# A change to a kernel

A Trainium2 kernel in Tile for eight cores. Each change is traced through the code before it is run; then its result is given, and at the end why.

## The inputs

From the reference program:

~~~python
kernel_name = 'mk_metaformer_d1_conv_nchw256_r2_8085ef'
_drawn_inputs = setup_float32
def setup_float32(seed: int=0):
    np.random.seed(seed)
    _w = jnp.asarray
    def _rec_inputs():
        import jax
        import jax.numpy as jnp
        _gk = jax.random.key(0)
        x = -0.0005153 + 1.001 * jax.random.normal(jax.random.fold_in(_gk, 1), (4, 128, 56, 56), jnp.float32)
        return x
    x = _rec_inputs()
    def _L0_conv_setup():
        import jax, jax.numpy as jnp
        import numpy as np
        B, C, G, K, S, P, R = (4, 128, 16, 7, 1, 3, 4)
        H = W = 56
        key = jax.random.key(0)
        k1, k2, k3 = jax.random.split(key, 3)
        x = jax.random.normal(k1, (B, C, H, W), jnp.float32)
        reduce_w = jax.random.normal(k2, (C // R, C), jnp.float32) * 0.05
        reduce_b = jnp.zeros((C // R,), jnp.float32)
        span_w = jax.random.normal(k3, (K * K * G, C // R), jnp.float32) * 0.05
        span_b = jnp.zeros((K * K * G,), jnp.float32)
        return {'x': x, 'reduce_w': reduce_w, 'reduce_b': reduce_b, 'span_w': span_w, 'span_b': span_b}
    _L0_conv_all = _L0_conv_setup()
    _L0_conv_in = {k: v for k, v in _L0_conv_all.items() if k in ('reduce_w', 'reduce_b', 'span_w', 'span_b')}
    del _L0_conv_all
    def _L0_ffn_setup():
        import jax, jax.numpy as jnp
        import numpy as np
        N_EXPERTS = 8
        TOP_K = 2
        key = jax.random.key(0)
        ks = jax.random.split(key, 5)
        B, T, C, E, H = (8, 1024, 128, 8, 341)
        scale = 1.0 / np.sqrt(C)
        return {'x': jax.random.normal(ks[0], (B, T, C), dtype=jnp.float32), 'router_w': jax.random.normal(ks[1], (E, C), dtype=jnp.float32) * scale, 'w1': jax.random.normal(ks[2], (E, H, C), dtype=jnp.float32) * scale, 'w2': jax.random.normal(ks[3], (E, C, H), dtype=jnp.float32) * (1.0 / np.sqrt(H)), 'w3': jax.random.normal(ks[4], (E, H, C), dtype=jnp.float32) * scale}
    _L0_ffn_all = _L0_ffn_setup()
    _L0_ffn_in = {k: v for k, v in _L0_ffn_all.items() if k in ('router_w', 'w1', 'w2', 'w3')}
    del _L0_ffn_all
    return {'x': x, 'L0_conv_reduce_w': _L0_conv_in['reduce_w'], 'L0_conv_reduce_b': _L0_conv_in['reduce_b'], 'L0_conv_span_w': _L0_conv_in['span_w'], 'L0_conv_span_b': _L0_conv_in['span_b'], 'L0_ffn_router_w': _L0_ffn_in['router_w'], 'L0_ffn_w1': _L0_ffn_in['w1'], 'L0_ffn_w2': _L0_ffn_in['w2'], 'L0_ffn_w3': _L0_ffn_in['w3']}
def setup_float32(seed=0):
    import zlib
    import numpy as np
    out = dict(_drawn_inputs(seed))
    spreads = {'L0_conv_reduce_b': (0.0, 0.1), 'L0_conv_span_b': (0.0, 0.1)}
    factors = {}
    for name, (base, spread) in spreads.items():
        noise = np.random.default_rng([zlib.crc32(name.encode()), seed]).standard_normal(out[name].shape)
        drawn = base * np.exp(spread * noise) if base else spread * noise
        out[name] = jnp.asarray(drawn.astype(out[name].dtype))
    for name, factor in factors.items():
        out[name] = (out[name] * factor).astype(out[name].dtype)
    return out
def setup_inputs():
    return {k: jnp.asarray(v).astype(jnp.bfloat16) for k, v in setup_float32(0).items()}
~~~

## The kernel

This version passes the check below.

~~~python
from contextlib import ExitStack
import concourse.bass as bass
from concourse import mybir
from concourse.kernels.custom_comms.operand import get_peer_info
from concourse.libnrt import ArmIdentity
DT = mybir.dt
AF = mybir.ActivationFunctionType
ALU = mybir.AluOpType
AX = mybir.AxisListType
BF, F32, F16 = DT.bfloat16, DT.float32, DT.float16
C, W, NE, HH = 128, 56, 8, 341
HC = 114
TOK = 784
CAP = 288
NS = NE * CAP
GC = 768
YP = 786
GA = 5
NA, NB = GA * CAP, (NE - GA) * CAP
MAGIC = 12582912.0
NT, TP = 7, 112
def input_shard_spec():
    return {"x": (("core_a", "core_b"), None, None, None)}
def kernel(tc, ins, outs):
    nc = tc.nc
    x = ins["x"]
    rw, rb = ins["L0_conv_reduce_w"], ins["L0_conv_reduce_b"]
    sw, sbias = ins["L0_conv_span_w"], ins["L0_conv_span_b"]
    wr, w1, w2, w3 = (ins["L0_ffn_" + n] for n in ("router_w", "w1", "w2", "w3"))
    out = outs[0]
    EN = mybir.EngineType
    T = {"P": 0.0, "A": 0.0, "D": 0.0, "G": 0.0}
    ready, used, banks = {}, {}, []
    def cost(key, op, n, out, quad):
        if key == "P":
            return max(25.0, n / 1.8) / (4 if quad else 1)
        if key == "A":
            return n / 1.2 + 60
        if key == "D":
            return (n / 1.85 if out.dtype == F16 and n > 300 else n / 0.96) + 70
        if n == NT:
            return 1460
        return n * 1.39 + 90 if op == "indirect_copy" else n / 0.6 + 100
    def track(key, op, a, k):
        if op not in ("matmul", "transpose", "activation", "memset", "reciprocal", "scalar_tensor_tensor", "tensor_copy",
                      "tensor_reduce", "tensor_scalar", "tensor_tensor", "indirect_copy"):
            return
        o = k.get("out", a[0])
        i = [v for v in list(a) + list(k.values()) if isinstance(v, bass.AP) and v is not o]
        n = o.free_size() if key == "P" else max([o.free_size()] + [v.free_size() for v in i if key == "D"])
        t = max([T[key], used.get("slot " + o.name, 0.0)] + [ready.get(v.name, 0.0) for v in i])
        T[key] = t + cost(key, op, n, o, "tile_position" in k and o.partition_size() == 32)
        ready[o.name] = T[key] + 110
        for v in [o] + i:
            used[v.name] = max(used.get(v.name, 0.0), T[key])
    class Timed:
        def __init__(self, eng, key):
            self.eng, self.key = eng, key
        def __getattr__(self, op):
            f = getattr(self.eng, op)
            if not callable(f):
                return f
            def call(*a, **k):
                track(self.key, op, a, k)
                return f(*a, **k)
            return call
    class NC:
        vector, scalar, tensor, gpsimd = Timed(nc.vector, "D"), Timed(nc.scalar, "A"), Timed(nc.tensor, "P"), Timed(nc.gpsimd, "G")
        sync = nc.sync
    def evac(o, i, cols, eng=None):
        if eng is None:
            t = ready.get(i.name, 0.0)
            eng = "A" if max(T["A"], t) + cols / 1.2 + 60 <= max(T["D"], t) + cols / 0.96 + 70 else "D"
        if eng == "A":
            NC.scalar.activation(o, i, AF.Copy)
        else:
            NC.vector.tensor_copy(o, i)
    def when(d):
        d = d() if callable(d) else d
        return 1e9 if d is None else d if isinstance(d, float) else ready.get(d[:].name, 0.0)
    def sched(*streams):
        live = list(streams)
        while live:
            best = None
            for g, bonus in live:
                key, deps = want.get(id(g)) or ("P", ())
                now = max(T["P"], T["A"], T["D"])
                if key == "P":
                    now = max(T["P"], now - 600)
                t = max(0.0, max([when(d) for d in deps] or [0.0]) - now - bonus)
                if best is None or t < best[0]:
                    best = t, g, bonus
            g = best[1]
            v = next(g, "end")
            if v == "end":
                live.remove(best[1:])
            else:
                want[id(g)] = (v[0], v[1:]) if v else None
    want = {}
    def merge(a, b, na=1, nb=1):
        live = [a, b]
        while live[0] is not None or live[1] is not None:
            for i, n in ((0, na), (1, nb)):
                for _ in range(n):
                    if live[i] is not None and next(live[i], "end") == "end":
                        live[i] = None
    def limit(g, n):
        for _ in range(n):
            yield next(g)
    def chain(*gens):
        for g in gens:
            yield from g
    def merge_gen(a, b):
        live = [a, b]
        while live:
            for g in list(live):
                if next(g, "end") == "end":
                    live.remove(g)
            yield
    def run(g):
        for _ in g:
            pass
    with ExitStack() as es:
        cst = es.enter_context(tc.tile_pool(name="cst", bufs=1))
        wk = es.enter_context(tc.tile_pool(name="wk", bufs=2))
        psp = es.enter_context(tc.tile_pool(name="psp", bufs=8, space=bass.MemoryType.PSUM))
        def pst(shape, dtype=F32, name="ps"):
            t = psp.tile(shape, dtype, name=name, tag="ps")
            banks.append(t[:].name)
            if len(banks) > 8:
                used["slot " + banks[-1]] = used.get(banks[-9], 0.0) + 110
            return t
        order = lambda: tc.manual_schedule(engines={EN.PE, EN.Activation, EN.DVE, EN.Pool, EN.SP})
        xb = cst.tile([128, 34, W], BF, name="xb")
        idn = cst.tile([128, 128], BF, name="idn")
        eps6 = cst.tile([128, 1], F32, name="eps6")
        cen = cst.tile([128, 128], BF, name="cen")
        onesm = cst.tile([128, 128], BF, name="onesm")
        rwn = cst.tile([32, 128], BF, name="rwn")
        spn = cst.tile([98, 8, 33], BF, name="spn")
        sbn = cst.tile([8, 98], BF, name="sbn")
        hrow = cst.tile([1, 33], BF, name="hrow")
        rwT = cst.tile([128, 128], BF, name="rwT")
        wrn = cst.tile([8, 128], BF, name="wrn")
        w1n = cst.tile([HC, NE, 3, 128], BF, name="w1n", tag="s0")
        w3n = cst.tile([HC, NE, 3, 128], BF, name="w3n", tag="s1")
        w2n = cst.tile([128, NE, HH], BF, name="w2n", tag="s2")
        xn = cst.tile([128, 34, W], BF, name="xn")
        xw = cst.tile([128, 6, 34, 16], BF, name="xw", tag="s4")
        spd = [cst.tile([128, 8, 160], BF, name=f"spd{o}") for o in range(2)]
        def startup():
            nc.scalar.preload_act_table_set("natural_log_exp_and_others")
            pid = nc.sync.partition_id()
            hb = pid & 1
            NC.vector.memset(xb[:, 0:3, :], 0.0)
            NC.vector.memset(xb[:, 31:34, :], 0.0)
            nc.sync.dma_start(out=xb[:, bass.ds(3 - hb * 3, 31), :], in_=x[0, :, bass.ds(hb * 25, 31), :])
            NC.gpsimd.memset(idn[:], 0.0)
            nc.gpsimd.affine_select(out=idn[:], in_=idn[:], pattern=[[-1, 128]], compare_op=ALU.not_equal, fill=1.0, base=0, channel_multiplier=1)
            NC.vector.memset(eps6[:], 1e-6)
            NC.vector.tensor_scalar(cen[:], idn[:], -1.0 / 128, None, op0=ALU.add)
            NC.vector.memset(onesm[:], 1.0 / 128)
            swv = sw[:, :].rearrange("(k p) r -> p k r", p=98)
            nc.scalar.dma_start(out=spn[:, :, 0:32], in_=swv)
            nc.scalar.dma_start(out=rwn[:], in_=rw[:, :])
            nc.scalar.dma_start(out=sbn[:], in_=sbias[:].rearrange("(k n) -> k n", k=8))
            nc.scalar.dma_start(out=hrow[:, 0:32], in_=rb[:].rearrange("(o n) -> o n", o=1))
            nc.scalar.dma_start(out=wrn[:], in_=wr[:, :])
            NC.vector.memset(hrow[:, 32:33], 1.0)
            NC.vector.memset(rwT[:], 0.0)
            for k in range(3):
                n = min(HC, HH - k * HC)
                nc.sync.dma_start(out=w1n[0:n, :, k, :], in_=w1[:, k * HC:k * HC + n, :].rearrange("e h c -> h e c"))
                nc.sync.dma_start(out=w3n[0:n, :, k, :], in_=w3[:, k * HC:k * HC + n, :].rearrange("e h c -> h e c"))
            nc.sync.dma_start(out=w2n[:], in_=w2[:, :, :].rearrange("e c h -> c e h"))
            NC.vector.memset(xw[:, 0, :, 0:3], 0.0)
            NC.vector.memset(xw[:, 5, :, 9:16], 0.0)
            for t in spd:
                NC.gpsimd.memset(t[:], 0.0)
        mhalf = cst.tile([TP, NT], F32, name="mhalf")
        NC.vector.memset(mhalf[:], -0.5)
        e4 = cst.tile([128, 4, 128], BF, name="e4")
        ce4 = cst.tile([128, 4, 128], BF, name="ce4")
        rs = cst.tile([128, 4], F32, name="rs")
        wrT = cst.tile([128, 8], BF, name="wrT")
        hbias = cst.tile([128, 1], F32, name="hbias")
        def table():
            nc.scalar.preload_act_table_set("silu_and_others")
            yield
        def masks():
            pt = pst([128, 8], BF)
            NC.tensor.transpose(pt[:], wrn[:], idn[0:8, 0:8])
            NC.vector.tensor_copy(wrT[:], pt[:])
            NC.vector.memset(e4[:], 0.0)
            yield
            for g in range(4):
                v = lambda t: t.rearrange("p (j g e) -> p g j e", g=4, e=8)[:, g]
                NC.vector.tensor_copy(v(e4[:, g, :]), v(idn[:]))
            yield
            NC.vector.tensor_reduce(rs[:], e4[:], axis=AX.X, op=ALU.add)
            NC.vector.tensor_scalar(rs[:], rs[:], 1.0 / 128, None, op0=ALU.mult)
            yield
            for g in range(4):
                NC.vector.tensor_scalar(ce4[:, g, :], e4[:, g, :], rs[:, g:g + 1], None, op0=ALU.subtract)
            yield
        K = {}
        def band(shape, dtype, pattern, fills, name, fill0=0.0):
            t = cst.tile(shape, dtype, name=name)
            NC.gpsimd.memset(t[:], fill0)
            for base, cm, op, fill in fills:
                nc.gpsimd.affine_select(out=t[:], in_=t[:], pattern=pattern, compare_op=op, fill=fill, base=base, channel_multiplier=cm)
            K[name] = t
        def routing_consts():
            for t in every:
                NC.gpsimd.memset(t[:], 0.0)
                yield
            band([TP, TP], BF, [[1, TP]], [(0, -1, ALU.is_gt, 0.0)], "ltri", 1.0)
            K["ones1"] = cst.tile([TP, TP], BF, name="ones1")
            NC.gpsimd.memset(K["ones1"][:], 1.0)
            yield
            K["eoff"] = cst.tile([1, NT, NE], BF, name="eoff")
            for e in range(NE):
                NC.gpsimd.memset(K["eoff"][:, :, e:e + 1], float(e * CAP - 1024))
            K["tie"] = cst.tile([TP, NE], F32, name="tie")
            for e in range(NE):
                NC.gpsimd.memset(K["tie"][:, e:e + 1], 1.0 + e * 2.0 ** -20)
            yield
            io = cst.tile([TP, 144, 2 * NT], DT.int32, name="io", tag="s3")
            nc.gpsimd.iota(io[:], pattern=[[1, 144], [0, 2 * NT]], base=0, channel_multiplier=0)
            yield
            K["ia"] = cst.tile([TP, 144, 2 * NT], F16, name="ia")
            NC.gpsimd.tensor_copy(K["ia"][:], io[:])
            yield
            K["ib"] = cst.tile([TP, 32, 2 * NT], F16, name="ib")
            NC.gpsimd.tensor_scalar(K["ib"][:], K["ia"][:, 0:32, :], -1024.0, None, op0=ALU.add)
            tki = cst.tile([TP, 2, NT], DT.int32, name="tki")
            nc.gpsimd.iota(tki[:], pattern=[[0, 2], [TP, NT]], base=0, channel_multiplier=1)
            K["tk"] = cst.tile([TP, 2 * NT], F16, name="tk")
            NC.gpsimd.tensor_copy(K["tk"][:], tki[:].rearrange("p a b -> p (a b)"))
            yield
            band([128, 8, 16], F16, [[0, 8], [-1, 16]], [(-32 * k, 1, ALU.not_equal, 1.0) for k in range(4)], "rep")
            yield
            band([TP, 8, 16], F16, [[0, 8], [-1, 16]], [(-16 * k, 1, ALU.not_equal, 1.0) for k in range(7)], "b16")
            yield
            band([TP, NT], F32, [[-16, NT]], [(0, 1, ALU.is_ge, 0.0)], "m7", 1.0)
            nc.gpsimd.affine_select(out=K["m7"][:], in_=K["m7"][:], pattern=[[16, NT]], compare_op=ALU.is_ge, fill=0.0, base=15, channel_multiplier=-1)
            yield
        def conv_weights():
            yield
            pt = pst([128, 32], BF)
            NC.tensor.transpose(pt[:], rwn[:], idn[0:32, 0:32])
            NC.vector.tensor_copy(rwT[:, 0:32], pt[:])
            NC.vector.memset(hbias[:], 0.0)
            ph = pst([33, 1])
            NC.tensor.matmul(ph[:], lhsT=hrow[:], rhs=idn[0:1, 0:1], start=True, stop=True)
            NC.vector.tensor_copy(hbias[0:33], ph[:])
            yield
            pt = pst([98, 8], BF)
            NC.tensor.transpose(pt[:], sbn[:], idn[0:8, 0:8])
            NC.vector.tensor_copy(spn[:, :, 32], pt[:])
            yield
            pt = pst([33, 8, 98], BF)
            for k in range(8):
                NC.tensor.transpose(pt[:, k, :], spn[:, k, :], idn[0:98, 0:98])
            for b, o in ((0, 0), (1, 49)):
                dst = spd[b][0:33, :, 32:144].rearrange("p k (y q) -> p k y q", q=16)[:, :, :, 0:7]
                for kk in range(8):
                    NC.vector.tensor_copy(dst[:, kk], pt[:, kk, o:o + 49].rearrange("p (y q) -> p y q", q=7))
                    if kk % 4 == 3:
                        yield
        def ln(r0, r1):
            n = (r1 - r0) * W
            xc = pst([128, 7 * W])
            NC.tensor.matmul(xc[:, 0:n], lhsT=cen[:], rhs=xb[:, r0:r1, :].rearrange("p a b -> p (a b)"), start=True, stop=True)
            sq = wk.tile([128, 7 * W], BF, name="sq")
            NC.scalar.activation(sq[:, 0:n], xc[:, 0:n], AF.Square)
            yield
            va = pst([128, 7 * W])
            NC.tensor.matmul(va[:, 0:n], lhsT=onesm[:], rhs=sq[:, 0:n], start=True, stop=True)
            lg = wk.tile([128, 7 * W], F32, name="ln")
            NC.scalar.activation(lg[:, 0:n], va[:, 0:n], AF.Ln, bias=eps6[:, 0:1])
            NC.scalar.activation(lg[:, 0:n], lg[:, 0:n], AF.Exp, scale=-0.5)
            yield
            xnf = xn[:, r0:r1, :].rearrange("p a b -> p (a b)")
            NC.vector.tensor_tensor(xnf, in0=xc[:, 0:n], in1=lg[:, 0:n], op=ALU.mult)
            NC.gpsimd.tensor_copy(xw[:, 0, r0:r1, 3:16], xn[:, r0:r1, 0:13])
            for tx in range(1, 5):
                (nc.vector if tx < 3 else nc.gpsimd).tensor_copy(xw[:, tx, r0:r1, :], xn[:, r0:r1, 10 * tx - 3:10 * tx + 13])
            NC.gpsimd.tensor_copy(xw[:, 5, r0:r1, 0:9], xn[:, r0:r1, 47:56])
            yield
        w1T = cst.tile([128, NE, 3, HC], BF, name="w1T")
        w3T = cst.tile([128, NE, 3, HC], BF, name="w3T")
        w2T = cst.tile([HC, NE, 3, 128], BF, name="w2T")
        def weight_prep():
            for e in range(NE):
                for wn, wT in ((w1n, w1T), (w3n, w3T)):
                    pt = pst([128, 3, HC], BF)
                    for k in range(3):
                        n = min(HC, HH - k * HC)
                        NC.tensor.transpose(pt[:, k, 0:n], wn[0:n, e, k, :], idn[0:n, 0:n])
                    evac(wT[:, e].rearrange("p a b -> p (a b)")[:, 0:HH], pt[:].rearrange("p a b -> p (a b)")[:, 0:HH], HH)
                    yield
                pt = pst([HC, 3, 128], BF)
                for k in range(3):
                    n = min(HC, HH - k * HC)
                    NC.tensor.transpose(pt[0:n, k, :], w2n[:, e, k * HC:k * HC + n], idn[:])
                evac(w2T[0:HC, e, 0:2, :], pt[0:HC, 0:2, :], 256)
                evac(w2T[0:HC - 1, e, 2, :], pt[0:HC - 1, 2, :], 128)
                yield
        hs = {}
        def reduce_h(hf):
            r0 = 14 * hf
            h = hs[hf] = wk.tile([128, 14, 60], BF, name="h")
            NC.gpsimd.memset(h[:, :, 56:60], 0.0)
            for k in range(2):
                ph = pst([128, 7 * W])
                NC.tensor.matmul(ph[:], lhsT=rwT[:], rhs=xn[:, r0 + 3 + 7 * k:r0 + 10 + 7 * k, :].rearrange("p a b -> p (a b)"), start=True, stop=True)
                NC.scalar.activation(h[:, 7 * k:7 * k + 7, 0:W], ph[:].rearrange("p (a b) -> p a b", b=W), AF.Identity, bias=hbias[:, 0:1])
                yield
        cv = {}
        def conv_b(hf):
            r0 = 14 * hf
            h = hs[hf]
            xt = wk.tile([128, 42, 128], BF, name="xt", tag="xt", bufs=1)
            B4 = [wk.tile([128, 4, 20, 42], BF, name="B", bufs=4) for _ in range(4)]
            cv[hf] = xt, B4
            def windows(i):
                t0, t1 = 8 * i, min(42, 8 * i + 8)
                pt = pst([128, 8, 128], BF)
                for t in range(t0, t1):
                    tx, ty = t // 7, t % 7
                    NC.tensor.transpose(pt[:, t - t0, :], xw[:, tx, r0 + 2 * ty:r0 + 2 * ty + 8, :].rearrange("p a b -> p (a b)"), idn[:])
                evac(xt[:, t0:t1, :], pt[:, 0:t1 - t0, :], (t1 - t0) * 128)
            for gp in range(8):
                for dy in range(2):
                    pb = [pst([128, 10, 42]) for _ in range(2)]
                    for dx in range(10):
                        for o in range(2):
                            st = 16 + (1 - dy) * 16 - dx
                            rhs = h[:, dy:14:2, dx:60:10].rearrange("p y t -> p t y")
                            NC.tensor.matmul(pb[o][:, dx, :], lhsT=spd[o][:, gp, st:st + 128], rhs=rhs, start=True, stop=True)
                    for o in range(2):
                        evac(B4[gp // 2][:, 2 * (gp % 2) + o, 10 * dy:10 * dy + 10, :], pb[o][:], 420)
                    yield
                if 1 <= gp < 7:
                    windows(gp - 1)
                    yield
        def conv_u(hf):
            xt, B4 = cv[hf]
            yield "P", B4[3]
            ur = wk.tile([128, 7, 8, W], BF, name="ur", bufs=1)
            cv[hf] = ur
            for ty in range(7):
                pu = pst([128, 8, 60])
                for tx in range(6):
                    t = tx * 7 + ty
                    nd = 10 if tx < 5 else 6
                    for j in range(4):
                        rhs = B4[j][:, :, :, t].rearrange("p g (y d) -> p (g y) d", y=2)[:, :, 0:nd]
                        NC.tensor.matmul(pu[32 * j:32 * j + 32, :, 10 * tx:10 * tx + nd], lhsT=xt[:, t, 32 * j:32 * j + 32], rhs=rhs, start=True, stop=True, tile_position=(0, 32 * j))
                evac(ur[:, ty], pu[:, :, 0:W], 448)
                yield
        def conv_e(hf, res):
            r0, ur = 14 * hf, cv[hf]
            yield "P", ur
            for msk, ident in ((ce4, cen), (e4, idn)):
                parts = []
                res.append(parts)
                for y0, y1 in ((0, 4), (4, 7)):
                    n = (y1 - y0) * 112
                    p = pst([128, 448])
                    for g in range(4):
                        NC.tensor.matmul(p[:, 0:n], lhsT=msk[:, g, :], rhs=ur[:, y0:y1, 2 * g:2 * g + 2, :].rearrange("p a b w -> p a (b w)"), start=(g == 0), stop=False)
                    NC.tensor.matmul(p[:, 0:n], lhsT=ident[:], rhs=xb[:, r0 + 3 + 2 * y0:r0 + 3 + 2 * y1, :].rearrange("p a b -> p (a b)"), start=False, stop=True)
                    parts.append((y0 * 112, n, p))
                    yield
        flat = lambda t: t.rearrange("p a b -> p (a b)")
        flat2 = lambda t: t.rearrange("p j a b -> p j (a b)")
        bc = lambda t: t.unsqueeze(2).to_broadcast([TP, NT, NE])
        def front(hf, res, F):
            part = lambda q, i: lambda: res[q][i][2] if len(res) > q and len(res[q]) > i else None
            ones1 = K["ones1"]
            yield "A", part(0, 0)
            sq = wk.tile([128, TOK], BF, name="sq2")
            hi = F["hi"] = wk.tile([128, TOK], BF, name="hi")
            lo = wk.tile([128, TOK], BF, name="lo")
            for i in range(2):
                o, n, p = res[0][i]
                evac(hi[:, o:o + n], p[:, 0:n], n)
                NC.scalar.activation(sq[:, o:o + n], p[:, 0:n], AF.Square)
                yield "D", hi
                NC.vector.tensor_tensor(lo[:, o:o + n], in0=p[:, 0:n], in1=hi[:, o:o + n], op=ALU.subtract)
                if i == 0:
                    yield "A", part(0, 1)
            yield "P", sq
            pv = pst([TP, NT])
            for k in range(NT):
                s = slice(k * TP, k * TP + TP)
                NC.tensor.matmul(pv[:, k:k + 1], lhsT=sq[:, s], rhs=onesm[:, 0:1], start=True, stop=True)
            yield "D", pv
            ve = wk.tile([TP, NT], F32, name="ve")
            NC.vector.tensor_scalar(ve[:], pv[:], 1e-5, None, op0=ALU.add)
            rstd = wk.tile([TP, NT], F32, name="rstd")
            NC.gpsimd.tensor_tensor(rstd[:], in0=ve[:], in1=mhalf[:], op=ALU.pow)
            rstb = F["rstb"] = wk.tile([TP, NT], BF, name="rstb")
            NC.gpsimd.tensor_copy(rstb[:], rstd[:])
            yield "P", lo
            pl = pst([TP, NT, NE])
            for k in range(NT):
                s = slice(k * TP, k * TP + TP)
                NC.tensor.matmul(pl[:, k, :], lhsT=hi[:, s], rhs=wrT[:], start=True, stop=False)
                NC.tensor.matmul(pl[:, k, :], lhsT=lo[:, s], rhs=wrT[:], start=False, stop=True)
            yield "D", pl
            m1 = wk.tile([TP, NT], F32, name="m1")
            NC.vector.tensor_reduce(m1[:], pl[:], axis=AX.X, op=ALU.max)
            yield "D", m1
            d = wk.tile([TP, NT, NE], F32, name="d")
            NC.vector.tensor_tensor(d[:], in0=pl[:], in1=bc(m1[:]), op=ALU.subtract)
            yield "D", d, rstd
            NC.vector.tensor_tensor(d[:], in0=d[:], in1=bc(rstd[:]), op=ALU.mult)
            yield "D", d
            dp = wk.tile([TP, NT, NE], F32, name="dp")
            NC.vector.scalar_tensor_tensor(dp[:], in0=d[:], scalar=1.0, in1=K["tie"][:].unsqueeze(1).to_broadcast([TP, NT, NE]), op0=ALU.subtract, op1=ALU.mult)
            th = F["th"] = wk.tile([TP, NT, NE], F32, name="th")
            NC.scalar.activation(th[:], d[:], AF.Tanh, scale=0.5)
            yield "D", dp
            NC.vector.tensor_reduce(m1[:], dp[:], axis=AX.X, op=ALU.max)
            yield "D", m1
            k1 = F["k1"] = wk.tile([TP, 2, NT, NE], F32, name="k12")
            NC.vector.tensor_tensor(k1[:, 0], in0=dp[:], in1=bc(m1[:]), op=ALU.is_equal)
            yield "D", k1
            d2 = wk.tile([TP, NT, NE], F32, name="d2")
            NC.vector.scalar_tensor_tensor(d2[:], in0=k1[:, 0], scalar=-1e30, in1=dp[:], op0=ALU.mult, op1=ALU.add)
            yield "D", d2
            m2 = wk.tile([TP, NT], F32, name="m2")
            NC.vector.tensor_reduce(m2[:], d2[:], axis=AX.X, op=ALU.max)
            yield "D", m2
            sel = wk.tile([TP, NT, NE], BF, name="sel")
            NC.vector.tensor_tensor(sel[:], in0=dp[:], in1=bc(m2[:]), op=ALU.is_ge)
            F["sel"] = sel
            yield "P", sel
            pp = pst([TP, NT, NE])
            ppf, self_ = flat(pp[:]), flat(sel[:])
            NC.tensor.matmul(ppf, lhsT=K["ltri"][:], rhs=self_, start=True, stop=False)
            NC.tensor.matmul(ppf, lhsT=ones1[0:1, :], rhs=flat(K["eoff"][:]), start=False, stop=False)
            for k in range(1, NT):
                NC.tensor.matmul(ppf[:, k * NE:], lhsT=ones1[:], rhs=self_[:, 0:(NT - k) * NE], start=False, stop=(k == NT - 1))
            NC.vector.tensor_tensor(k1[:, 1], in0=sel[:], in1=k1[:, 0], op=ALU.subtract)
            F["k12"] = k1
            yield "D", pp, k1
            sp_ = wk.tile([TP, 2, NT, NE], F32, name="sp_")
            NC.vector.tensor_tensor(flat2(sp_[:]), in0=ppf.unsqueeze(1).to_broadcast([TP, 2, NT * NE]), in1=flat2(k1[:]), op=ALU.mult)
            yield "D", sp_
            s12 = wk.tile([TP, 2 * NT], F32, name="s12")
            NC.vector.tensor_reduce(s12[:], sp_[:].rearrange("p j a b -> p (j a) b"), axis=AX.X, op=ALU.add)
            F["s12"] = s12
            yield "D", s12
            sa = wk.tile([TP, 2 * NT], F32, name="sa")
            NC.vector.tensor_scalar(sa[:], s12[:], -7.5, 1.0 / 16, op0=ALU.add, op1=ALU.mult)
            yield "D", sa
            NC.vector.tensor_scalar(sa[:], sa[:], MAGIC, None, op0=ALU.add)
            yield "D", sa
            sa16 = wk.tile([TP, 2 * NT], F16, name="sa16")
            NC.vector.tensor_scalar(sa16[:], sa[:], MAGIC - 64.0, None, op0=ALU.subtract)
            yield "D", sa16
            sb16 = wk.tile([TP, 2 * NT], F16, name="sb16")
            NC.vector.scalar_tensor_tensor(sb16[:], in0=sa16[:], scalar=-16.0, in1=s12[:], op0=ALU.mult, op1=ALU.add)
            oa = wk.tile([TP, 144, 2 * NT], F16, name="oa", bufs=1)
            NC.vector.tensor_tensor(oa[:], in0=K["ia"][:], in1=sa16[:].unsqueeze(1).to_broadcast([TP, 144, 2 * NT]), op=ALU.is_equal)
            ob = wk.tile([TP, 32, 2 * NT], F16, name="ob")
            NC.vector.tensor_tensor(ob[:], in0=K["ib"][:], in1=sb16[:].unsqueeze(1).to_broadcast([TP, 32, 2 * NT]), op=ALU.is_equal)
            yield "D", ob
            NC.vector.tensor_tensor(ob[:], in0=ob[:], in1=K["tk"][:].unsqueeze(1).to_broadcast([TP, 32, 2 * NT]), op=ALU.mult)
            yield "P", ob
            pi = pst([128, 144])
            for j in range(2 * NT):
                c = j % 4
                NC.tensor.matmul(pi[32 * c:32 * c + 32, :], lhsT=ob[:, :, j], rhs=oa[:, :, j], start=(j < 4), stop=(j >= 2 * NT - 4), tile_position=(0, 32 * c))
            yield "D", pi
            ix16 = wk.tile([128, 144], F16, name="ix16")
            NC.vector.tensor_copy(ix16[:], pi[:])
            yield "P", ix16
            pr = pst([128, 144])
            NC.tensor.matmul(pr[:], lhsT=flat(K["rep"][:]), rhs=ix16[:], start=True, stop=True)
            yield "D", pr, lambda: F.get("tn")
            tn = F["tn"]
            gix = F["gix"] = wk.tile([128, 144], DT.uint16, name="gix")
            NC.vector.tensor_scalar(gix[:], pr[:], float(TOK - 1), None, op0=ALU.min)
            xg = cst.tile([128, NS], BF, name=f"xg{hf}", tag=f"s{hf}")
            for k in range(3):
                NC.gpsimd.indirect_copy(xg[:, k * GC:(k + 1) * GC], tn[:], gix[:, k * 48:k * 48 + 48], i_know_this_is_slow=True)
                if k == 0:
                    F["xg0"] = T["G"] + 110.0
            F["xg"] = xg
        def side(hf, res, F):
            part = lambda q, i: lambda: res[q][i][2] if len(res) > q and len(res[q]) > i else None
            two = lambda t: flat(t).unsqueeze(1).to_broadcast([TP, 2, NT * NE])
            get = lambda n: lambda: F.get(n)
            yield "A", part(1, 0)
            yix = wk.tile([128, 2, 2, 50], DT.uint16, name="yix")
            NC.gpsimd.memset(yix[:], 0)
            t_bf = F["t_bf"] = wk.tile([128, TOK], BF, name="t_bf")
            for i in range(2):
                o, n, p = res[1][i]
                evac(t_bf[:, o:o + n], p[:, 0:n], n)
                if i == 0:
                    yield "A", part(1, 1)
            yield "P", get("rstb")
            pb = [pst([128, 4, TP]) for _ in range(2)]
            for k in range(NT):
                NC.tensor.matmul(pb[k // 4][:, k % 4, :], lhsT=F["rstb"][:, k:k + 1].to_broadcast([TP, 128]), rhs=idn[0:TP, 0:TP], start=True, stop=True)
            yield "D", pb[0]
            hi = F["hi"]
            tn = wk.tile([128, TOK], BF, name="tn")
            NC.vector.tensor_tensor(tn[:, 0:448], in0=hi[:, 0:448], in1=flat(pb[0][:]), op=ALU.mult)
            yield "D", pb[1]
            NC.vector.tensor_tensor(tn[:, 448:784], in0=hi[:, 448:784], in1=flat(pb[1][:, 0:3, :]), op=ALU.mult)
            F["tn"] = tn
            yield "D", get("th")
            th = F["th"]
            den = wk.tile([TP, NT, NE], F32, name="den")
            NC.vector.tensor_scalar(den[:], th[:], -1.0, 1.0, op0=ALU.mult, op1=ALU.add)
            yield "D", den
            NC.vector.reciprocal(den[:], den[:])
            yield "D", den
            ex = wk.tile([TP, NT, NE], F32, name="ex")
            NC.vector.scalar_tensor_tensor(ex[:], in0=th[:], scalar=1.0, in1=den[:], op0=ALU.add, op1=ALU.mult)
            yield "P", get("sel")
            pc = pst([TP, NE])
            for k in range(NT):
                NC.tensor.matmul(pc[:], lhsT=K["ones1"][:], rhs=F["sel"][:, k, :], start=(k == 0), stop=(k == NT - 1))
            yield "D", ex
            z = wk.tile([TP, NT], F32, name="z")
            NC.vector.tensor_reduce(z[:], ex[:], axis=AX.X, op=ALU.add)
            yield "D", pc
            NC.vector.tensor_reduce(F["mxc"][:, hf:hf + 1], pc[:], axis=AX.X, op=ALU.max)
            yield "D", get("k12")
            ge = wk.tile([TP, 2, NT, NE], F32, name="ge")
            NC.vector.tensor_tensor(flat2(ge[:]), in0=two(ex[:]), in1=flat2(F["k12"][:]), op=ALU.mult)
            ok = wk.tile([TP, 2], F32, name="ok")
            NC.vector.tensor_scalar(ok[:, 0:1], F["mxc"][:, hf:hf + 1], float(CAP), None, op0=ALU.is_le)
            NC.vector.tensor_scalar(ok[:, 1:2], F["mxc"][:, hf:hf + 1], float(CAP), None, op0=ALU.is_gt)
            yield "D", get("s12")
            r12 = wk.tile([TP, 2 * NT, NT], F16, name="r12")
            NC.vector.scalar_tensor_tensor(r12[:], in0=F["s12"][:].unsqueeze(2).to_broadcast([TP, 2 * NT, NT]), scalar=float(NS - 1 - 1024), in1=K["m7"][:].unsqueeze(1).to_broadcast([TP, 2 * NT, NT]), op0=ALU.min, op1=ALU.mult)
            yield "D", ge
            g12 = wk.tile([TP, 2, NT], F32, name="g12")
            NC.vector.tensor_reduce(g12[:], ge[:], axis=AX.X, op=ALU.add)
            yield "D", g12
            gs = wk.tile([TP, NT], F32, name="gs")
            NC.vector.tensor_tensor(gs[:], in0=g12[:, 0], in1=g12[:, 1], op=ALU.add)
            yield "D", gs
            NC.vector.scalar_tensor_tensor(gs[:], in0=z[:], scalar=1e-9, in1=gs[:], op0=ALU.mult, op1=ALU.add)
            yield "D", gs
            NC.vector.reciprocal(gs[:], gs[:])
            yield "P", r12, get("xg")
            pq = pst([128, 2, 49])
            NC.tensor.matmul(flat(pq[:]), lhsT=flat(K["b16"][:]), rhs=flat(r12[:]), start=True, stop=True)
            yield "D", gs
            gb = wk.tile([TP, 2, NT], BF, name="gb")
            NC.vector.scalar_tensor_tensor(gb[:], in0=g12[:], scalar=ok[:, 0:1], in1=gs[:].unsqueeze(1).to_broadcast([TP, 2, NT]), op0=ALU.mult, op1=ALU.mult)
            yield "D", pq
            NC.vector.tensor_scalar(yix[:, 0, :, 0:49], pq[:], 1024.0, float(NA), op0=ALU.add, op1=ALU.min)
            NC.vector.tensor_scalar(yix[:, 1, :, 0:49], pq[:], 1024.0 - NA + 1, 0.0, op0=ALU.add, op1=ALU.max)
            F["yix"] = yix
            F["ge"], F["gs"], F["ok"] = ge, gs, ok
            F["gb"] = gb
        def ffn(hf, F):
            yield "P", lambda: F.get("xg0")
            xg = F["xg"]
            ya_, yb_ = F["ya"] = cst.tile([128, NA + 1], BF, name=f"ya{hf}"), cst.tile([128, NB + 1], BF, name=f"yb{hf}")
            NC.vector.memset(ya_[:, NA:NA + 1], 0.0)
            NC.vector.memset(yb_[:, 0:1], 0.0)
            F["yg"] = {}
            F["gbc"] = gbc = cst.tile([128, 2, TOK], BF, name=f"gbc{hf}", tag=("s2", "s3")[hf])
            todo = []
            pys = {}
            def second(e, k, hh):
                m = min(HC, HH - k * HC)
                if k == 0:
                    pys[e] = pst([128, CAP])
                NC.tensor.matmul(pys[e][:], lhsT=w2T[0:m, e, k, :], rhs=hh[0:m], start=(k == 0), stop=(k == 2))
                if k == 2:
                    dst = ya_[:, e * CAP:e * CAP + CAP] if e < GA else yb_[:, 1 + (e - GA) * CAP:1 + (e - GA) * CAP + CAP]
                    evac(dst, pys.pop(e)[:], CAP)
                    if e in (GA - 1, NE - 1):
                        gather(e // GA if e < NE - 1 else 1)
            def gather(g):
                for j in range(2):
                    yg = cst.tile([128, YP], BF, name=f"yg{g}{j}")
                    NC.gpsimd.indirect_copy(yg[:], (ya_, yb_)[g][:], F["yix"][:, g, j, :], i_know_this_is_slow=True)
                    F["yg"][g, j] = yg
            for e in range(NE):
                se = slice(e * CAP, e * CAP + CAP)
                for k in range(3):
                    if e == 1 and k == 0:
                        yield "P", lambda: F.get("gb")
                    gb = F.get("gb")
                    m = min(HC, HH - k * HC)
                    p1 = pst([HC, CAP])
                    p3 = pst([HC, CAP])
                    NC.tensor.matmul(p1[0:m], lhsT=w1T[:, e, k, 0:m], rhs=xg[:, se], start=True, stop=True)
                    NC.tensor.matmul(p3[0:m], lhsT=w3T[:, e, k, 0:m], rhs=xg[:, se], start=True, stop=True)
                    sl = wk.tile([HC, CAP], BF, name="sl", bufs=3)
                    NC.scalar.activation(sl[0:m], p1[0:m], AF.Silu)
                    hh = wk.tile([HC, CAP], BF, name="hh", bufs=5)
                    NC.vector.tensor_tensor(hh[0:m], in0=sl[0:m], in1=p3[0:m], op=ALU.mult)
                    todo.append((e, k, hh))
                    if len(todo) > 3:
                        second(*todo.pop(0))
                    if e in (1, 2) and k < 2:
                        j, (k0, k1_) = e - 1, ((0, 4), (4, 7))[k]
                        p = pst([128, 4, TP])
                        for kk in range(k0, k1_):
                            NC.tensor.matmul(p[:, kk - k0, :], lhsT=gb[:, j, kk:kk + 1].to_broadcast([TP, 128]), rhs=idn[0:TP, 0:TP], start=True, stop=True)
                        n = (k1_ - k0) * TP
                        evac(gbc[:, j, k0 * TP:k1_ * TP], p[:, 0:k1_ - k0, :].rearrange("p a b -> p (a b)"), n)
                    yield
            while todo:
                second(*todo.pop(0))
                yield
        def combine(hf, F, o_sb, lag):
            po = [pst([128, 392]) for _ in range(2)]
            for i in range(2):
                NC.tensor.matmul(po[i][:], lhsT=idn[:], rhs=F["t_bf"][:, 392 * i:392 * i + 392], start=True, stop=False)
            for g, j in ((0, 0), (0, 1), (1, 0), (1, 1)):
                yg = F["yg"][g, j]
                ym = wk.tile([128, TOK], BF, name="ym")
                NC.vector.tensor_tensor(ym[:], in0=yg[:, 0:TOK], in1=F["gbc"][:, j, :], op=ALU.mult)
                for _ in range(lag):
                    yield
                for i in range(2):
                    NC.tensor.matmul(po[i][:], lhsT=idn[:], rhs=ym[:, 392 * i:392 * i + 392], start=False, stop=(g == 1 and j == 1))
            NC.scalar.activation(o_sb[:, 0:392], po[0][:], AF.Copy)
            NC.vector.tensor_copy(o_sb[:, 392:784], po[1][:])
        def ffn_dense():
            acc = cst.tile([128, 2, TOK], F32, name="acc", tag="s4")
            tmp = wk.tile([128, 3, 448], BF, name="tmp", tag="xt", bufs=1)
            tg, sl, hh = (tmp[:, i] for i in range(3))
            nc.vector.memset(acc[:], 0.0)
            for f in F:
                ge1 = wk.tile([TP, NT, NE], F32, name="ge1")
                nc.vector.tensor_tensor(ge1[:], in0=f["ge"][:, 0], in1=f["ge"][:, 1], op=ALU.add)
                nc.vector.tensor_tensor(ge1[:], in0=ge1[:], in1=bc(f["gs"][:]), op=ALU.mult)
                f["gt"] = wk.tile([TP, NT, NE], BF, name="gt")
                nc.vector.tensor_scalar(f["gt"][:], ge1[:], f["ok"][:, 1:2], None, op0=ALU.mult)
            pg, py = pst([128, 4, TP]), pst([128, 448])
            p1, p3 = pst([HC, 448]), pst([HC, 448])
            with tc.For_i(0, NE, 1) as e:
                we = bass.ds(e, 1)
                for hf in range(2):
                    tn, gt = F[hf]["tn"], F[hf]["gt"]
                    for k0, k1_ in ((0, 4), (4, 7)):
                        n = (k1_ - k0) * TP
                        s = slice(k0 * TP, k1_ * TP)
                        for k in range(k0, k1_):
                            nc.tensor.matmul(pg[:, k - k0, :], lhsT=gt[:, k, we].to_broadcast([TP, 128]), rhs=idn[0:TP, 0:TP], start=True, stop=True)
                        nc.vector.tensor_tensor(tg[:, 0:n], in0=tn[:, s], in1=pg[:].rearrange("p a b -> p (a b)")[:, 0:n], op=ALU.mult)
                        for k in range(3):
                            m = min(HC, HH - k * HC)
                            nc.tensor.matmul(p1[0:m, 0:n], lhsT=w1T[:, we, k, 0:m], rhs=tn[:, s], start=True, stop=True)
                            nc.tensor.matmul(p3[0:m, 0:n], lhsT=w3T[:, we, k, 0:m], rhs=tg[:, 0:n], start=True, stop=True)
                            nc.scalar.activation(sl[0:m, 0:n], p1[0:m, 0:n], AF.Silu)
                            nc.vector.tensor_tensor(hh[0:m, 0:n], in0=sl[0:m, 0:n], in1=p3[0:m, 0:n], op=ALU.mult)
                            nc.tensor.matmul(py[:, 0:n], lhsT=w2T[0:m, we, k, :], rhs=hh[0:m, 0:n], start=(k == 0), stop=(k == 2))
                        nc.vector.tensor_tensor(acc[:, hf, s], in0=acc[:, hf, s], in1=py[:, 0:n], op=ALU.add)
            for hf in range(2):
                t_bf = F[hf]["t_bf"]
                nc.vector.tensor_tensor(t_bf[:], in0=t_bf[:], in1=acc[:, hf], op=ALU.add)
        every = [cst.tile([128, 8, TOK], BF, name=f"every{i}") for i in range(2)]
        PA = {(a.node_id_4, a.logical): a.pa for a in (ArmIdentity(k, n=512) for k in range(512))}
        mine = [cst.tile([128, TOK], BF, name=f"mine{i}") for i in range(2)]
        mxc = cst.tile([TP, 2], DT.int32, name="mxc")
        F = [{"mxc": mxc}, {"mxc": mxc}]
        R = [[], []]
        def send(cc, hf):
            for arm in tc.SwitchCoreId([EN.Pool], n=512):
                rank = arm.logical % 8
                root = PA[arm.node_id_4, arm.logical - rank]
                if rank:
                    to = get_peer_info(arm.pa, root)
                    cc.remote_dma(every[hf][:, rank, :], mine[hf][:], remote_sem=cc.sems[4 * hf + rank // 2], pid=to.peer_pid, routing_id=to.peer_routing_id, dma_engine_mask=to.peer_dma_mask)
                else:
                    if hf == 0:
                        cc.wait_entry_barrier(synchronizes=[every[hf][:]])
                    for b in range(4):
                        inc = sum(bin(get_peer_info(PA[arm.node_id_4, arm.logical + r], root).peer_dma_mask).count("1") for r in range(max(1, 2 * b), 2 * b + 2))
                        cc.wait_inc(cc.sems[4 * hf + b], inc, acquire=[every[hf][:, max(1, 2 * b):2 * b + 2, :]])
            o_hf = lambda b, r: out[b].rearrange("c (h y) w -> c h (y w)", h=2)[:, r, hf * TOK:hf * TOK + TOK]
            nc.sync.dma_start(out=o_hf(0, 0), in_=mine[hf][:])
            nc.sync.dma_start(out=o_hf(0, 1), in_=every[hf][:, 1, :])
            for b in range(1, 4):
                eng = nc.scalar if b == 2 and hf == 1 else nc.sync
                eng.dma_start(
                    out=out[b].rearrange("c (h y) w -> c h (y w)", h=2)[:, :, hf * TOK:hf * TOK + TOK],
                    in_=every[hf][:, 2 * b:2 * b + 2, :],
                )
        with order():
            startup()
            merge(merge_gen(merge_gen(ln(0, 7), ln(7, 14)), ln(14, 20)), conv_weights())
            run(reduce_h(0))
            prep = merge_gen(weight_prep(), routing_consts())
            merge(conv_b(0), chain(ln(20, 27), ln(27, 34), reduce_h(1), table(), masks(), limit(prep, 9)), 1, 1)
            merge(conv_u(0), limit(prep, 7))
            b1 = conv_b(1)
            late = lambda f, *a: (yield from f(*a))
            y = chain(merge_gen(late(conv_e, 0, R[0]), merge_gen(limit(b1, 8), limit(prep, 4))), merge_gen(b1, prep), late(conv_u, 1), late(conv_e, 1, R[1]), late(front, 1, R[1], F[1]))
            sched((late(front, 0, R[0], F[0]), 250), (late(side, 0, R[0], F[0]), 150), (y, 200), (late(side, 1, R[1], F[1]), 100), (late(ffn, 0, F[0]), 0))
            mxa = cst.tile([TP, 1], DT.int32, name="mxa")
            NC.vector.tensor_reduce(mxa[:], mxc[:], axis=AX.X, op=ALU.max)
            g1 = ffn(1, F[1])
            for _ in range(6):
                next(g1)
        rv = nc.values_load(mxa[0:1, 0:1], min_val=0, max_val=2 * TOK)
        with tc.If(rv > CAP, preferred_fallthrough_block=False):
            ffn_dense()
        with tc.collective(replica_groups=[list(range(8))], shared_outs=[t[:] for t in every], sems=8) as cc:
            with order():
                for _ in combine(0, F[0], mine[0], 2):
                    next(g1)
            send(cc, 0)
            with order():
                run(g1)
                run(combine(1, F[1], mine[1], 0))
            send(cc, 1)
~~~

## The check

Each version is built for the chip and then run in the instruction-level simulator with its race detector on. The run must end, and the outputs must be finite and agree with the reference within bounds. A version can fail by a data race, a semaphore race, a deadlock, NaN or inf, wrong values, a read of memory that it has not written, or a refusal by the build. The simulator fills memory that was never written with NaN and refuses most reads of bytes that still belong to an earlier tile. Tile gives a tile its slot at its first write; tiles of one tag take their slots in the order in which the code first writes them, while other ready work may be reordered; a deadlock over slots is found when the kernel is built.

## Change 1, to the kernel above

~~~diff
--- before.py
+++ after.py
@@ -211,9 +211,6 @@
                 nc.gpsimd.affine_select(out=t[:], in_=t[:], pattern=pattern, compare_op=op, fill=fill, base=base, channel_multiplier=cm)
             K[name] = t
         def routing_consts():
-            for t in every:
-                NC.gpsimd.memset(t[:], 0.0)
-                yield
             band([TP, TP], BF, [[1, TP]], [(0, -1, ALU.is_gt, 0.0)], "ltri", 1.0)
             K["ones1"] = cst.tile([TP, TP], BF, name="ones1")
             NC.gpsimd.memset(K["ones1"][:], 1.0)
~~~

### Trace

1. The single hunk deletes, at the head of `routing_consts`, `for t in every: NC.gpsimd.memset(t[:], 0.0)` and its `yield`. It touches `every0` and `every1`, bf16 `[128, 8, 784]`, 12,544 bytes per partition each; two Pool instructions; two yields of a generator inside `prep`; and two `track` calls that advance `T["G"]`.

2. Generator counts. `limit` does `yield next(g)`, so an exhausted `prep` would raise. `weight_prep` yields 3 times for each of 8 experts, 24 in all, and `merge_gen` yields once per round. The bounded draws are 9 + 7 + 4 = 20, below 24. `routing_consts` now has 8 yields (ones1, tie, io, ia, tk, rep, b16, m7) instead of 10. They are used up in rounds 1 to 8, so every `K` entry exists before `front` reads `K["ones1"]`. The shorter generator is harmless.

3. Tag order. `io` uses tag `s3`, and `gbc1` takes it later in `ffn(1, ...)`. `io` is still first written before `gbc1`, and its readers, `K["ia"]`'s copy among them, come in the same early Pool stretch. `w1n`, `w3n` and `w2n` keep their order on `s0` to `s2`. No slot order on these tags moves.

4. Cost model. Each memset had 6,272 elements, and 6272 / 0.6 + 100 is about 10,553, so `T["G"]` falls by about 21,100 in total. This can change `ready` for Pool-written tiles, hence choices in `evac` and `sched`. Data dependencies still go through the tiles, and PSUM tiles are still requested in code order. Nothing printed shows a cycle arising, though the exact new order is not hand-computable.

5. Other writers of `every`. Search by name: `cc.remote_dma(every[hf][:, rank, :], mine[hf][:], ...)` names `every` as destination, under `if rank:`, with `pid=to.peer_pid` where `to = get_peer_info(arm.pa, root)`. The bytes land in the root's SBUF. On the root, `cc.wait_inc(..., acquire=[every[hf][:, max(1, 2 * b):2 * b + 2, :]])` covers index 1, then 2-3, 4-5, 6-7. No compute instruction writes `every`.

6. Root, rank 0. Senders are ranks 1 to 7, filling indices 1 to 7. The output DMAs read `mine[hf]` for batch 0 half 0, `every[hf][:, 1, :]` for batch 0 half 1, and `every[hf][:, 2b:2b+2, :]` for b = 1, 2, 3. Is index 0 read? It is not: the DMA reads begin at 1. So the root's output does not need the zeros.

7. Ranks 1 to 7. Are the output DMAs limited to the root? The `for arm in tc.SwitchCoreId(...)` loop ends before `o_hf`; `nc.sync.dma_start(out=o_hf(0, 1), in_=every[hf][:, 1, :])` and the `for b in range(1, 4)` loop stand at function level, with no rank condition. All eight cores run them. On rank 3, for example, the remote DMA writes index 3 on the root only; rank 3's own `every0` receives nothing. Yet its queues read indices 1 to 7, 7 x 784 x 2 = 10,976 bytes per partition, twice over for hf 0 and 1.

8. Could those bytes hold something written under another name? `every0` and `every1` come from `cst`, bufs=1, with their own names as tags and no sharing. The deleted memset was their only local writer. On seven cores the bytes are therefore unwritten, filled with NaN, and read by the DMAs to `out`. The Trainium skill describes a DMA as moving bytes; nothing in it would turn these into zeros.

9. Order of remote writes. The memset also gave `every` a local write before `cc.wait_entry_barrier(synchronizes=[every[hf][:]])`. With it gone, no earlier local write on the root remains for peers to race with, so that ordering has nothing left to protect. `shared_outs=[t[:] for t in every]` now names tiles with no earlier write, while a tile takes its slot at its first write. Whether the collective's builder refuses that is not shown.

10. Weighing. The unwritten reads on ranks 1 to 7 are certain on every schedule and start with `send(cc, 0)`. They would show as a read of never-written memory, or as NaN in those cores' outputs; the read itself comes first. A build complaint about unallocated shared tiles is possible but rests on unseen code. A pass would need the seven non-root cores to go unchecked. The forecast is a failure by reading memory that was never written.

Verdict before the run: it reads memory that it has not written, or goes out of bounds (chance of passing: 13 in 100).

### Result

The version read memory that it had not written, or went out of bounds.

~~~text
concourse.bass_interp.WorkerFailure: Worker process crashed during simulation: 3 (exit code 1)
Worker 3 raised RuntimeError: Attempt to read data for sbuf tensor every0_131 (id: 33) accessed memory that's uninitialized
~~~

## Why change 1 failed

Another version passed the same check. Against the failing version:

~~~diff
--- before.py
+++ after.py
@@ -211,6 +211,9 @@
                 nc.gpsimd.affine_select(out=t[:], in_=t[:], pattern=pattern, compare_op=op, fill=fill, base=base, channel_multiplier=cm)
             K[name] = t
         def routing_consts():
+            for t in every:
+                for k in range(2):
+                    nc.sync.dma_start(out=t[:, 4 * k:4 * k + 4, :], in_=x[0].rearrange("c a b -> c (a b)").rearrange("c (k n) -> c k n", k=4))
             band([TP, TP], BF, [[1, TP]], [(0, -1, ALU.is_gt, 0.0)], "ltri", 1.0)
             K["ones1"] = cst.tile([TP, TP], BF, name="ones1")
             NC.gpsimd.memset(K["ones1"][:], 1.0)
~~~

Seven of the eight cores read tiles that nothing on them writes. In `send`, only the `if rank:` arm issues `cc.remote_dma(every[hf][:, rank, :], mine[hf][:], ...)`, aimed at `root`, so the data lands only in rank 0's `every`. The output DMAs follow the `SwitchCoreId` loop with no rank condition. Worker 3 therefore reads `every[0][:, 1, :]` and the slices `2 * b:2 * b + 2` for b = 1 to 3 from its own SBUF. The deleted `NC.gpsimd.memset(t[:], 0.0)` was the only local writer. The message names `every0_131` on worker 3; which of its DMAs read first is not printed.

The repair's loop `for t in every` with the two `nc.sync.dma_start(out=t[:, 4 * k:4 * k + 4, :], ...)` writes all 8 slices of both tiles with pieces of `x[0]`. That silences the check: apart from a core's own `mine`, which goes to batch 0 half 0, the non-root outputs still hold no result.

The deciding rule comes from the check's text and the message: a `dma_start` may not read never-written SBUF. On a chip (not run) rank 0 reads only indices 1 to 7, which the seven senders fill, and `mine`. The other cores would copy stale bytes where the passing versions copy zeros or `x`, and both of those are accepted. Only the checker objects.

The trace in hindsight. The forecast was right, and for the right cause. Step 7 decided it: the DMAs stand after the arm loop, so rank 3 reads seven slices, 7 x 784 x 2 = 10,976 bytes per partition, that only the root receives. Step 8 closed it by finding no other local writer. The recounts hold: 8 yields left in `routing_consts`, 9 + 7 + 4 = 20 bounded draws, 12,544 bytes per tile. The result settles step 9's doubt about the builder, since the failure arose during simulation, and step 10's choice between a refused read and NaN. Step 4's new order stayed a guess with no bearing on the fault.

To carry over. When an initialising write to a collective's receive buffer is removed, check each rank separately: whether the rank receives data there, and whether code outside the rank arms reads it anyway.
